# A change to a kernel

A Trainium2 kernel in Tile for eight cores. Each change is traced through the code before it is run; then its result is given, and at the end why.

## The inputs

From the reference program:

~~~python
kernel_name = 'mk_hybrid_d1_jaxref_r8_ca2995'
~~~

The reference program's inputs, by name, type and shape, before any split over the cores:

~~~text
L0_attn_a_x: bfloat16 [4, 1024, 128]
L0_attn_a_Wq: bfloat16 [128, 128]
L0_attn_a_Wk: bfloat16 [128, 128]
L0_attn_a_Wv: bfloat16 [128, 128]
L0_attn_a_Wo: bfloat16 [128, 128]
L0_attn_b_Wq: bfloat16 [128, 128]
L0_attn_b_bq: bfloat16 [128]
L0_attn_b_Wk: bfloat16 [128, 128]
L0_attn_b_bk: bfloat16 [128]
L0_attn_b_Wv: bfloat16 [128, 128]
L0_attn_b_bv: bfloat16 [128]
L0_attn_b_Wa: bfloat16 [16, 128]
L0_attn_b_ba: bfloat16 [16]
L0_attn_b_Wb: bfloat16 [16, 128]
L0_attn_b_bb: bfloat16 [16]
L0_attn_b_conv_q: bfloat16 [128, 1, 4]
L0_attn_b_conv_k: bfloat16 [128, 1, 4]
L0_attn_b_conv_v: bfloat16 [128, 1, 4]
L0_attn_b_Wo: bfloat16 [128, 128]
L0_attn_b_bo: bfloat16 [128]
L0_ffn_gate_w: bfloat16 [128, 8]
L0_ffn_w1: bfloat16 [8, 128, 256]
L0_ffn_w2: bfloat16 [8, 256, 128]
L0_ffn_w3: bfloat16 [8, 128, 256]
~~~

## The kernel

This version passes the check below. Parts that the changes do not touch are left out, as marked.

~~~python
import contextlib
import numpy as np
import ml_dtypes
import concourse.bass as bass
import concourse.tile as tile
from concourse import mybir
BF = mybir.dt.bfloat16
F32 = mybir.dt.float32
FP = mybir.dt.float16
ACT = mybir.ActivationFunctionType
OP = mybir.AluOpType
AX = mybir.AxisListType
def input_shard_spec():
    return {"L0_attn_a_x": (("core_a", "core_b"), None, None)}
def _pack(d, dt):
    offs, cols, o = {}, [], 0
    for k, v in d.items():
        offs[k] = (o, v.shape[1])
        cols.append(v)
        o += v.shape[1]
    return np.concatenate(cols, 1).astype(dt), offs
def _constants():
    bf = {"ident": np.eye(128)}
    cb = np.zeros((128, 512))
# ... lines 25 to 28 left out
    bmq = np.zeros((128, 128))
    bmk = np.zeros((128, 128))
# ... lines 31 to 39 left out
    bf["j8z"] = np.concatenate([np.tile(np.eye(8), (16, 1)), np.zeros((128, 8))], 1)
    rep = np.zeros((128, 128))
    rep[:16] = np.kron(np.eye(16), np.ones((1, 8)))
    bf["rep"] = rep
    se = np.zeros((8, 1024))
    for e in range(8):
        se[e, e * 128:(e + 1) * 128] = 1.0
    f = {"ident": np.eye(128), "j8": np.tile(np.eye(8), (16, 1)),
         "mhalf": np.full((128, 8), -0.5), "half": np.full((128, 8), 0.5), "ee": np.full((128, 8), np.e)}
    km = np.zeros((128, 128))
    qv = np.zeros((128, 1))
    kv = np.zeros((128, 1))
    for j in range(4):
        km[32 * j + 8, 32 * j + 9] = -1.0
# ... lines 54 to 63 left out
def kernel(tc, ins, outs):
    nc = tc.nc
    V, S, G, T = nc.vector, nc.scalar, nc.gpsimd, nc.tensor
# ... lines 67 to 71 left out
    EPS = 1e-5
    pid = nc.sync.partition_id()
    half = pid % 2
    es = contextlib.ExitStack()
    cp = es.enter_context(tc.tile_pool(name="const", bufs=1))
    wp = es.enter_context(tc.tile_pool(name="work", bufs=1))
    sp = es.enter_context(tc.tile_pool(name="small", bufs=4))
    x = [wp.tile([128, 4, 128], BF, name="x%d" % i) for i in range(2)]
    xflat = ins["L0_attn_a_x"][:, :, :].rearrange("b s e -> (b s) e")
    nc.sync.dma_start(out=x[0][:], in_=xflat[bass.ds(half * 512, 512), :].rearrange("(p k) e -> p k e", p=128))
    nc.sync.dma_start(out=x[1][:], in_=xflat[bass.ds(512 - half * 512, 512), :].rearrange("(p k) e -> p k e", p=128))
    cst = cp.tile([128, blob.shape[1]], BF, name="cst")
    wa = [cp.tile([128, 128], BF, name="wa%d" % i) for i in range(4)]
    S.dma_start(out=wa[0][:], in_=ins["L0_attn_a_Wq"][:, :])
    S.dma_start(out=cst[:], in_=cb_d[:, :])
    S.dma_start(out=wa[1][:], in_=ins["L0_attn_a_Wk"][:, :])
    cstf = cp.tile([128, fblob.shape[1]], F32, name="cstf")
    S.dma_start(out=cstf[:], in_=fb_d[:, :])
    S.dma_start(out=wa[2][:], in_=ins["L0_attn_a_Wv"][:, :])
    S.dma_start(out=wa[3][:], in_=ins["L0_attn_a_Wo"][:, :])
    def C(k):
        o, n = offs[k]
        return cst[:, o:o + n]
    def CF(k):
        o, n = foffs[k]
        return cstf[:, o:o + n]
    vv = wp.tile([128, 8, 16, 32], FP, name="vv")
    G.memset(vv[:], 1.0)
    Q = nc.sync
    gw = cp.tile([128, 8], BF, name="gw")
    Q.dma_start(out=gw[:], in_=ins["L0_ffn_gate_w"][:, :])
    w1 = cp.tile([128, 8, 256], BF, name="w1")
    w3 = cp.tile([128, 8, 256], BF, name="w3")
    w2 = cp.tile([128, 8, 2, 128], BF, name="w2")
# ... lines 106 to 108 left out
    sele = cp.tile([8, 1024], BF, name="sele")
    Q.dma_start(out=sele[:], in_=se_d[:, :])
    ctab = cp.tile([128, 32], F32, name="ctab")
    Q.dma_start(out=ctab[:], in_=core_d[bass.ds(pid * 128, 128), :])
    wb = cp.tile([128, 4, 128], BF, name="wb")
    for i, k in enumerate(("Wq", "Wk", "Wv", "Wo")):
        Q.dma_start(out=wb[:, i, :], in_=ins["L0_attn_b_" + k][:, :])
    wab = cp.tile([16, 2, 128], BF, name="wab")
    Q.dma_start(out=wab[:, 0, :], in_=ins["L0_attn_b_Wa"][:, :])
    Q.dma_start(out=wab[:, 1, :], in_=ins["L0_attn_b_Wb"][:, :])
    bias_bf = cp.tile([128, 16], BF, name="bias_bf")
# ... lines 120 to 123 left out
    gbias = cp.tile([16, 2], BF, name="gbias")
    Q.dma_start(out=gbias[:, 0:1], in_=ins["L0_attn_b_ba"][:].unsqueeze(1))
    Q.dma_start(out=gbias[:, 1:2], in_=ins["L0_attn_b_bb"][:].unsqueeze(1))
    brow = cp.tile([1, 3, 128], BF, name="brow")
    for i, k in enumerate(("bq", "bk", "bv")):
        Q.dma_start(out=brow[:, i, :], in_=ins["L0_attn_b_" + k][:].unsqueeze(0))
    borow = cp.tile([1, 128], BF, name="borow")
    Q.dma_start(out=borow[:], in_=ins["L0_attn_b_bo"][:].unsqueeze(0))
    ident = C("ident")
    idt = cp.tile([128, 128], FP, name="idt")
    identh = idt[:]
    nident = cp.tile([128, 128], BF, name="nident")
    ones = cp.tile([128, 128], BF, name="ones")
    G.memset(ones[:], 1.0)
    zer = cp.tile([128, 128], BF, name="zer")
    V.memset(zer[:], 0.0)
    def hot(out, n, w=512):
        for _ in range(n):
            T.matmul(out, lhsT=zer[:], rhs=C("cb")[:, 0:w], start=False, stop=True, skip_group_check=True)
    def ln_stats(srcs, tag):
        n = len(srcs)
        mv = sp.tile([128, n, 2], F32, name="mv", tag="mv" + tag, bufs=1)
        st = sp.tile([128, n, 6], F32, name="bst", tag="bst" + tag, bufs=1)
        for k in range(n):
            V.bn_stats(out=st[:, k, :], in_=srcs[k])
        for k in range(n):
            V.bn_aggr(out=mv[:, k, :], in_=st[:, k, :])
        rs = sp.tile([128, n], F32, name="rs", tag="rs" + tag, bufs=1)
        V.tensor_scalar(out=rs[:], in0=mv[:, :, 1], scalar1=EPS, scalar2=None, op0=OP.add)
        G.tensor_tensor(out=rs[:], in0=rs[:], in1=CF("mhalf")[:, 0:n], op=OP.pow)
        return mv, rs
    def ln_apply(mv, rs, srcs, dsts):
        for k in range(len(srcs)):
            V.tensor_scalar(out=dsts[k], in0=srcs[k], scalar1=mv[:, k, 0:1], scalar2=rs[:, k:k + 1],
                            op0=OP.subtract, op1=OP.mult)
    def layernorm(srcs, dsts, tag, mid=None):
        n = len(srcs)
        mv = sp.tile([128, n, 2], F32, name="mv", tag="mv" + tag, bufs=1)
        for k in range(n):
            st = sp.tile([128, 6], F32, name="bst", tag="bst")
            V.bn_stats(out=st[:], in_=srcs[k])
            V.bn_aggr(out=mv[:, k, :], in_=st[:])
        rs = sp.tile([128, n], F32, name="rs", tag="rs" + tag, bufs=1)
        V.tensor_scalar(out=rs[:], in0=mv[:, :, 1], scalar1=EPS, scalar2=None, op0=OP.add)
        G.tensor_tensor(out=rs[:], in0=rs[:], in1=CF("mhalf")[:, 0:n], op=OP.pow)
# ... lines 169 to 173 left out
    x1 = wp.tile([128, 4, 128], F32, name="x1")
    x2 = wp.tile([128, 4, 128], F32, name="x2")
    wbT = cp.tile([128, 3, 128], BF, name="wbT")
    woT = cp.tile([128, 128], BF, name="woT")
    gateT = cp.tile([128, 2, 128], BF, name="gateT")
    bias = cp.tile([128, 16], F32, name="bias")
    gb = cp.tile([128, 2], F32, name="gb")
    dconv = cp.tile([128, 12, 128], BF, name="dconv")
    be8 = cp.tile([128, 8, 128], BF, name="be8")
    gwf = cp.tile([128, 8], F32, name="gwf")
    xn = [wp.tile([128, 4, 128], FP, name="xn%d" % i) for i in range(2)]
    xnT = [wp.tile([128, 512], FP, name="xnT%d" % i) for i in range(2)]
    wqT = wp.tile([128, 512], FP, name="wqT")
    wkT = wp.tile([128, 512], FP, name="wkT")
    wvT = wp.tile([128, 128], BF, name="wvT")
    qT = [wp.tile([128, 512], FP, name="qT%d" % g) for g in range(4)]
    kT = [wp.tile([128, 1024], FP, name="kT%d" % g) for g in range(4)]
    wopad = wp.tile([128, 4, 4, 32], BF, name="wopad")
    wopT = wp.tile([128, 4, 128], BF, name="wopT")
    oT = wp.tile([128, 4, 512], FP, name="oT")
    recs = wp.tile([128, 4, 16], F32, name="recs")
    with tc.tile_pool(name="attA", bufs=1) as ap, tc.psum_pool(name="psA", bufs=1) as pp, \
            tc.manual_schedule(engines={mybir.EngineType.PE, mybir.EngineType.Activation, mybir.EngineType.DVE, mybir.EngineType.Pool}):
        def misc(shape, dt=F32, name="ms"):
            return pp.tile(shape, dt, name=name, tag="ms", bufs=1)
        def pkt():
            return [pp.tile([128, 512], F32, name="pk%d" % i, tag="pk%d" % i, bufs=1) for i in range(2)]
        def idle(n):
            ps = pp.tile([128, 2, 512], F32, name="sc", tag="sc", bufs=2)
            for _ in range(n):
                T.matmul(ps[:, 0, :], lhsT=zer[:], rhs=C("cb"), start=True, stop=True)
        def trans(i, eng):
            pt = pp.tile([128, 4, 128], FP, name="ptr", tag="sc", bufs=2)
            for k in range(4):
                T.transpose(pt[:, k, :], xn[i][:, k, :], identh)
            if eng is S:
                S.copy(out=xnT[i][:], in_=pt[:])
            else:
                V.tensor_copy(out=xnT[i][:], in_=pt[:])
# ... lines 213 to 219 left out
        ps = misc([128, 512])
        T.matmul(ps[:], lhsT=wa[1][:], rhs=C("cb"), start=True, stop=True)
        S.copy(out=wkT[:], in_=ps[:])
        pk = pkt()
        T.matmul(pk[0][:], lhsT=wa[0][:], rhs=C("cb"), start=True, stop=True)
        S.copy(out=wqT[:], in_=pk[0][:])
        idle(7)
        T.matmul(pk[1][:, 0:128], lhsT=wa[2][:], rhs=ident, start=True, stop=True)
        S.copy(out=wvT[:], in_=pk[1][:, 0:128])
# ... lines 229 to 234 left out
        def kbias(g, km):
            pv = misc([128, 1])
            T.matmul(pv[:], lhsT=CF("km"), rhs=km, start=True, stop=True)
            kb = ap.tile([128, 1], F32, name="kb", tag="kb", bufs=2)
            V.tensor_tensor(out=kb[:], in0=pv[:], in1=CF("kvec"), op=OP.add)
            return kb
        def project0():
            r7 = float(1.0 / np.sqrt(7.0))
            sq = ap.tile([128, 3, 512], FP, name="sq", tag="sq", bufs=2)
            km = ap.tile([128, 3], F32, name="km0")
# ... lines 245 to 268 left out
        def project(g):
# ... lines 270 to 274 left out
            sq = ap.tile([128, 3, 512], FP, name="sq", tag="sq", bufs=2)
            s7 = ap.tile([128, 3, 512], FP, name="s7", tag="s7", bufs=2)
            def square(w, p):
                V.tensor_scalar(out=s7[:, w, :], in0=p, scalar1=float(1.0 / 7.0), scalar2=None, op0=OP.mult)
                V.tensor_tensor(out=sq[:, w, :], in0=p, in1=s7[:, w, :], op=OP.mult)
# ... lines 280 to 288 left out
            km = ap.tile([128, 3], F32, name="km", tag="km", bufs=2)
# ... lines 290 to 302 left out
        def values(i):
            ps = misc([128, 512])
            for kt in range(4):
                T.matmul(ps[:, kt * 128:(kt + 1) * 128], lhsT=xnT[i][:, kt * 128:(kt + 1) * 128], rhs=wvT[:], start=True, stop=True)
            pv = ps[:].rearrange("p (t h d) -> p t h d", t=4, d=8)
            V.tensor_copy(out=vv[:, 4 * i:4 * i + 4, :, 0:8], in_=pv)
            V.tensor_tensor(out=vv[:, 4 * i:4 * i + 4, :, 16:24], in0=pv, in1=vv[:, 4 * i:4 * i + 4, :, 0:8], op=OP.subtract)
            yield
            yield
        def prep_wo():
            ps = misc([128, 4, 128])
            for g in range(4):
                T.matmul(ps[:, g, :], lhsT=wopad[:, g, :, :], rhs=ident, start=True, stop=True)
            V.tensor_copy(out=wopT[:], in_=ps[:])
            yield
            yield
        def prep_b():
# ... lines 320 to 336 left out
            gm = ap.tile([128, 8], F32, name="gm")
# ... lines 338 to 340 left out
        CH = 2
# ... lines 342 to 346 left out
        def finish_group(g):
            asb = asbs[g]
            pd = misc([128, 4, 4])
            for k in range(4):
                T.matmul(pd[:, k, :], lhsT=asb[:, k * 128:(k + 1) * 128], rhs=C("selc"), start=True, stop=True)
            V.reciprocal(out=recs[:, g, :], in_=pd[:].rearrange("p a b -> p (a b)"))
            rh = ap.tile([128, 16, 2], BF, name="rh", tag="rh", bufs=2)
            V.tensor_copy(out=rh[:, :, 0], in_=recs[:, g, :])
            V.tensor_tensor(out=rh[:, :, 1], in0=recs[:, g, :], in1=rh[:, :, 0], op=OP.subtract)
            rx = ap.tile([128, 2, 16, 32], BF, name="rx", tag="rx", bufs=2)
            for i in range(2):
                V.tensor_copy(out=rx[:, i], in_=rh[:, :, i].unsqueeze(2).to_broadcast([128, 16, 32]))
            yield
            yield
            pr = misc([128, 4, 128])
            for k in range(4):
                for i in range(2):
                    T.matmul(pr[:, k, :], lhsT=rx[:, i, 4 * k:4 * k + 4, :].rearrange("p a b -> p (a b)"), rhs=ident,
                             start=(i == 0), stop=(i == 1))
            V.tensor_tensor(out=oT[:, g, :], in0=asb[:], in1=pr[:].rearrange("p a b -> p (a b)"), op=OP.mult)
            yield
        def flush(items):
            for (g, kt, j, pt, idx) in items:
                if (kt, j) == (0, 0):
                    av[g] = pp.tile([128, 512], F32, name="av", tag="av", bufs=1)
                T.matmul(av[g][32 * j:32 * j + 32, :], lhsT=vv[:, kt, 4 * g + j, :], rhs=pt[:, idx, :],
                         start=(kt == 0), stop=(kt == 7), tile_position=(0, 32 * j))
                cur[0] = av[g] if (kt, j) != (7, 3) else None
                if (kt, j) == (7, 3):
                    done.append(g)
                    asbs[g] = ap.tile([128, 512], FP, name="asb", tag="asb", bufs=2)
                    V.tensor_scalar(out=asbs[g][:], in0=av[g][:], scalar1=float(2.0 ** -10), scalar2=None, op0=OP.mult)
# ... lines 379 to 381 left out
        def step():
            while bg:
                try:
                    next(bg[0])
                    started[:] = [1]
                    return
                except StopIteration:
                    bg.pop(0)
                    started.clear()
        def late_k():
            late()
            yield
# ... lines 394 to 396 left out
        for ci, c0 in enumerate(range(0, len(units), CH)):
# ... lines 398 to 402 left out
            ps = pp.tile([128, CH, 512], F32, name="sc", tag="sc", bufs=2)
# ... lines 404 to 406 left out
            pt = ap.tile([128, CH, 512], FP, name="pt", tag="pt", bufs=7)
# ... lines 408 to 424 left out
        po = misc([128, 4, 128])
        for k in range(4):
            for g in range(4):
                T.matmul(po[:, k, :], lhsT=oT[:, g, k * 128:(k + 1) * 128], rhs=wopT[:, g, :], start=(g == 0), stop=(g == 3))
            if k % 2:
                V.tensor_tensor(out=x1[:, k - 1:k + 1, :], in0=po[:, k - 1:k + 1, :], in1=x[0][:, k - 1:k + 1, :], op=OP.add)
    good = wp.tile([128, 65], BF, name="good")
    flag = wp.tile([1, 1], mybir.dt.int32, name="flag")
    G.tensor_copy(out=bias[:, 0:3], in_=bias_bf[:, 0:3])
    G.tensor_copy(out=bias[:, 4:16], in_=bias_bf[:, 4:16])
    for i in range(12):
        G.tensor_scalar(out=dconv[:, i, :], in0=ident, scalar1=bias[:, 4 + i:5 + i], scalar2=1.0, op0=OP.mult, op1=OP.mult)
    for e in range(8):
        G.tensor_scalar(out=be8[:, e, :], in0=C("bo"), scalar1=CF("j8")[:, e:e + 1], scalar2=1.0, op0=OP.mult, op1=OP.mult)
    m2 = [cp.tile([128, 2, 8], F32, name="m2_%d" % i) for i in range(4)]
    for m in m2:
        G.memset(m[:], -3.0e38)
    def ffn(xi, write, tag, m2s):
        with tc.tile_pool(name="ffn" + tag, bufs=1) as ap, tc.psum_pool(name="psF" + tag, bufs=1) as pp, \
                tc.manual_schedule(engines={mybir.EngineType.PE, mybir.EngineType.Activation, mybir.EngineType.DVE, mybir.EngineType.Pool}):
            def misc(shape, dt=F32):
                return pp.tile(shape, dt, name="ms", tag="ms", bufs=2)
            xbT = [ap.tile([128, 256], FP, name="xbT%d" % i) for i in range(2)]
            xr = ap.tile([128, 2, 8, 256], FP, name="xr")
# ... lines 449 to 451 left out
            def up(n):
                hf, e = units[n]
                pa = pp.tile([128, 2, 256], F32, name="pa", tag="pa", bufs=2)
                for f in range(2):
                    T.matmul(pa[:, f, :], lhsT=w1[:, e, f * 128:(f + 1) * 128], rhs=xbT[hf][:], start=True, stop=True)
                sa = ap.tile([128, 2, 256], BF, name="sa", tag="sa", bufs=8)
                S.activation(out=sa[:], in_=pa[:], func=ACT.Silu)
                sas[n] = sa
            def pre(hf):
# ... lines 461 to 466 left out
                xfT = ap.tile([128, 256], F32, name="xfT", tag="xfT", bufs=2)
# ... lines 468 to 472 left out
                xf = ap.tile([128, 2, 128], FP, name="xf", tag="xf", bufs=2)
# ... lines 474 to 478 left out
                lg = ap.tile([128, 2, 8], F32, name="lg", tag="lg", bufs=2)
# ... lines 480 to 482 left out
                m8 = ap.tile([128, 2, 8], F32, name="m8", tag="m8", bufs=2)
                rp = ap.tile([128, 2, 8], F32, name="rp", tag="rp", bufs=2)
                for k in range(2):
                    V.max(out=m8[:, k, :], in_=lg[:, k, :])
                d = ap.tile([128, 2], F32, name="d", tag="d", bufs=2)
                V.tensor_tensor(out=d[:], in0=m8[:, :, 1], in1=m8[:, :, 0], op=OP.subtract)
                V.tensor_tensor(out=d[:], in0=d[:], in1=ln[1][:], op=OP.mult)
                ww = ap.tile([128, 2], F32, name="ww", tag="ww", bufs=2)
                G.tensor_tensor(out=ww[:], in0=CF("ee")[:, 0:2], in1=d[:], op=OP.pow)
# ... lines 492 to 495 left out
                is1 = ap.tile([128, 2, 8], F32, name="is1", tag="is1", bufs=2)
                V.tensor_tensor(out=is1[:], in0=lg[:], in1=m8[:, :, 0:1].to_broadcast([128, 2, 8]), op=OP.is_equal)
                sl = ap.tile([128, 2, 8], F32, name="sl", tag="sl", bufs=2)
                V.tensor_scalar(out=sl[:], in0=rp[:], scalar1=-1.0e38, scalar2=None, op0=OP.is_lt)
                yield
                gg = ap.tile([128, 3, 2], F32, name="gg", tag="gg", bufs=2)
# ... lines 502 to 507 left out
                rt = ap.tile([128, 2, 8], FP, name="rt", tag="rt", bufs=2)
# ... lines 509 to 513 left out
                rtT = ap.tile([8, 256], FP, name="rtT", tag="rtT", bufs=2)
# ... lines 515 to 517 left out
            def route(n, E):
                hf, e = units[n]
                pb = pp.tile([128, 2, 256], F32, name="pb", tag="pb", bufs=3)
                for i in range(2):
                    T.matmul(pb[:, i, :], lhsT=sele[:, (e + i) * 128:(e + i + 1) * 128], rhs=rtTs[hf][:], start=True, stop=True)
                xs = xbT[hf][:].unsqueeze(1).to_broadcast([128, 2, 256])
                if E is None:
                    V.tensor_tensor(out=xr[:, hf, e:e + 2, :], in0=xs, in1=pb[:], op=OP.mult)
                else:
                    rb = ap.tile([128, 2, 256], FP, name="rb", tag="rb", bufs=4)
                    S.copy(out=rb[:], in_=pb[:])
                    E.tensor_tensor(out=xr[:, hf, e:e + 2, :], in0=xs, in1=rb[:], op=OP.mult)
            py = pp.tile([128, 4, 128], F32, name="py", tag="py")
            hs = {}
            def down(n):
                hf, e = units[n]
                h = hs.pop(n)
                for k in range(2):
                    for f in range(2):
                        T.matmul(py[:, 2 * hf + k, :], lhsT=h[:, f, k * 128:(k + 1) * 128], rhs=w2[:, e, f, :],
                                 start=(e == 0 and f == 0 and k == 0 and hf == 0), stop=(e == 7 and f == 1), skip_group_check=True)
                if e == 7:
                    write(hf, py[:, 2 * hf:2 * hf + 2, :])
# ... lines 541 to 550 left out
            next(g1)
            route(0, None)
            up(3)
            route(2, V)
            if tag == "1":
                V.tensor_scalar(out=good[:, 0:64], in0=recs[:].rearrange("p a b -> p (a b)"), scalar1=2048.0, scalar2=None, op0=OP.is_le)
            for n, (hf, e) in enumerate(units):
                pb = pp.tile([128, 2, 256], F32, name="pb", tag="pb", bufs=3)
                for f in range(2):
                    T.matmul(pb[:, f, :], lhsT=w3[:, e, f * 128:(f + 1) * 128], rhs=xr[:, hf, e, :], start=True, stop=True)
                h = ap.tile([128, 2, 256], BF, name="h", tag="h", bufs=3)
                if n % 4 == 3:
                    b16 = ap.tile([128, 2, 256], BF, name="b16", tag="b16", bufs=2)
# ... lines 564 to 577 left out
            if tag == "1":
                pg = misc([1, 64])
                T.matmul(pg[:], lhsT=ones[:, 0:1], rhs=good[:, 0:64], start=True, stop=True)
                cnt = ap.tile([1, 1], F32, name="cnt")
                V.tensor_reduce(out=cnt[:], in_=pg[:], op=OP.add, axis=AX.X)
                V.tensor_scalar(out=flag[:], in0=cnt[:], scalar1=float(128 * 64) - 0.5, scalar2=None, op0=OP.is_lt)
    def w1out(hf, py):
        V.tensor_tensor(out=x2[:, 2 * hf:2 * hf + 2, :], in0=py, in1=x1[:, 2 * hf:2 * hf + 2, :], op=OP.add)
    ffn(x1, w1out, "1", m2[0:2])
    def exact_attention():
        with tc.tile_pool(name="exA", bufs=1) as ap, tc.psum_pool(name="psX", bufs=1) as pp:
            bq = ap.tile([128, 2, 128], F32, name="bqf")
            V.tensor_copy(out=bq[:, 0, :], in_=C("bmq"))
            V.tensor_copy(out=bq[:, 1, :], in_=C("bmk"))
            for g in range(4):
                qf = ap.tile([128, 512], F32, name="qf", tag="qf")
                kf = ap.tile([128, 2, 512], F32, name="kf", tag="kf")
                for w, dst, xs in ((wqT, qf[:], xnT[0]), (wkT, kf[:, 0, :], xnT[0]), (wkT, kf[:, 1, :], xnT[1])):
                    ps = pp.tile([128, 512], F32, name="xp", tag="xp", bufs=2)
                    T.matmul(ps[:], lhsT=w[:, g * 128:(g + 1) * 128], rhs=xs[:], start=True, stop=True)
                    s7 = ap.tile([128, 512], F32, name="s7", tag="xs7", bufs=2)
                    V.tensor_scalar(out=s7[:], in0=ps[:], scalar1=float(1.0 / 7.0), scalar2=None, op0=OP.mult)
                    V.tensor_tensor(out=s7[:], in0=ps[:], in1=s7[:], op=OP.mult)
                    V.tensor_copy(out=dst, in_=ps[:])
                    p2 = pp.tile([128, 512], F32, name="xp", tag="xp", bufs=2)
                    T.matmul(p2[:], lhsT=bq[:, 0 if w is wqT else 1, :], rhs=s7[:], start=True, stop=True)
                    V.tensor_tensor(out=dst, in0=p2[:], in1=dst, op=OP.add)
                for j in range(4):
                    for k in range(4):
                        ps = pp.tile([128, 2, 512], F32, name="xs", tag="xs", bufs=1)
                        for i in range(2):
                            T.matmul(ps[:, i, :], lhsT=qf[32 * j:32 * j + 32, k * 128:(k + 1) * 128], rhs=kf[32 * j:32 * j + 32, i, :],
                                     start=True, stop=True, tile_position=(32 * j, 0))
                        st = ap.tile([128, 3], F32, name="st", tag="xst", bufs=2)
                        p2 = ps[:].rearrange("p a b -> p (a b)")
                        V.tensor_reduce(out=st[:, 0:1], in_=p2, op=OP.max, axis=AX.X)
                        sh = ap.tile([128, 1024], F32, name="sh", tag="xsh", bufs=2)
                        V.tensor_scalar(out=sh[:], in0=p2, scalar1=st[:, 0:1], scalar2=None, op0=OP.subtract)
                        S.activation(out=sh[:], in_=sh[:], func=ACT.Exp, scale=0.125)
                        V.tensor_reduce(out=st[:, 1:2], in_=sh[:], op=OP.add, axis=AX.X)
                        V.reciprocal(out=st[:, 2:3], in_=st[:, 1:2])
                        pb = ap.tile([128, 8, 128], FP, name="pb", tag="xpb", bufs=2)
                        V.tensor_scalar(out=pb[:].rearrange("p a b -> p (a b)"), in0=sh[:], scalar1=st[:, 2:3], scalar2=None, op0=OP.mult)
                        pt = pp.tile([128, 8, 128], FP, name="xt", tag="xt", bufs=1)
                        for t in range(8):
                            T.transpose(pt[:, t, :], pb[:, t, :], identh)
                        pT = ap.tile([128, 8, 128], FP, name="pT", tag="xpT", bufs=2)
                        V.tensor_copy(out=pT[:], in_=pt[:])
                        pv = pp.tile([128, 128], F32, name="xv", tag="xv", bufs=1)
                        for t in range(8):
                            T.matmul(pv[32 * j:32 * j + 32, :], lhsT=vv[:, t, 4 * g + j, :], rhs=pT[:, t, :], start=(t == 0), stop=(t == 7),
                                     tile_position=(0, 32 * j))
                        V.tensor_copy(out=oT[32 * j:32 * j + 32, g, k * 128:(k + 1) * 128], in_=pv[32 * j:32 * j + 32, :])
            po = pp.tile([128, 4, 128], F32, name="xo", tag="xo", bufs=1)
            for k in range(4):
                for g in range(4):
                    T.matmul(po[:, k, :], lhsT=oT[:, g, k * 128:(k + 1) * 128], rhs=wopT[:, g, :], start=(g == 0), stop=(g == 3))
            V.tensor_tensor(out=x1[:], in0=po[:], in1=x[0][:], op=OP.add)
        ffn(x1, w1out, "x", m2[0:2])
    fv = nc.values_load(flag[0:1, 0:1], min_val=0, max_val=1)
    with tc.If(fv > 0):
        exact_attention()
    x3 = wp.tile([128, 4, 128], F32, name="x3")
    CC, NT, SG, J = 8, 64, 8, 8
    with tc.tile_pool(name="attB", bufs=1) as ap, tc.psum_pool(name="psB", bufs=1) as pp, \
            tc.manual_schedule(engines={mybir.EngineType.DVE, mybir.EngineType.Pool}):
        def pj(shape=[128, 512], dt=F32):
            return pp.tile(shape, dt, name="pj", tag="pj", bufs=3)
        def pc(shape, dt=F32):
            return pp.tile(shape, dt, name="pc", tag="pc", bufs=2)
        def tok(t):
            return t.rearrange("p (s j t) -> p s j t", s=SG, j=J)
        def col(t):
            return t.rearrange("p (t j s) -> p s j t", t=CC, j=J)
        def tcv(t):
            return t.rearrange("p (t c) -> p t c", t=CC)
        NN = ap.tile([128, NT, 16], BF, name="NN")
        xb = ap.tile([128, 4, 128], FP, name="xb")
# ... lines 656 to 661 left out
        xbT = ap.tile([128, 512], FP, name="xbTb")
        edge = ap.tile([128, 4], FP, name="edge")
        halo = ap.tile([128, 8, 4], FP, name="halo")
        u = ap.tile([128, 3, 515], BF, name="u")
        qkr = [ap.tile([128, 512], F32, name="qkr%d" % i) for i in range(2)]
        qkv = [ap.tile([128, 512], FP if i < 2 else BF, name="qkv%d" % i) for i in range(3)]
        aT = ap.tile([128, 512], F32, name="aT")
        bT = ap.tile([128, 512], F32, name="bT")
        hx = ap.tile([128, 4], FP, name="hx")
        pt = pj([128, 4, 128], FP)
        for k in range(4):
            T.transpose(pt[:, k, :], xb[:, k, :], identh)
        V.tensor_copy(out=edge[:, 0:2], in_=pt[:, 2:4, 127])
        V.tensor_copy(out=edge[:, 2:4], in_=pt[:, 0:2, 0])
        V.tensor_copy(out=xbT[:].rearrange("p (c k) -> p k c", k=4), in_=pt[:])
# ... lines 677 to 680 left out
        flags = ap.tile([128, 2], F32, name="flags")
        V.tensor_reduce(out=flags[:], in_=ctab[:, 0:16].rearrange("p (a b) -> p a b", a=2), op=OP.add, axis=AX.X)
# ... lines 683 to 686 left out
        hp = ap.tile([128, 4, 8], F32, name="hp")
# ... lines 688 to 690 left out
        hs = ap.tile([128, 4], F32, name="hs")
        V.tensor_reduce(out=hs[:], in_=hp[:], op=OP.add, axis=AX.X)
        V.tensor_copy(out=hx[:], in_=hs[:])
        ph = pc([128, 3, 4])
        hu = ap.tile([128, 3, 4], F32, name="hu")
# ... lines 696 to 698 left out
        S.activation(out=hu[:], in_=ph[:], func=ACT.Silu)
        V.tensor_scalar(out=u[:, :, 0:2], in0=hu[:, :, 0:2], scalar1=flags[:, 0:1], scalar2=None, op0=OP.mult)
        V.tensor_scalar(out=u[:, :, 514:515], in0=hu[:, :, 2:3], scalar1=flags[:, 1:2], scalar2=None, op0=OP.mult)
        def conv(i, dst):
            ps = pj()
            for t in range(4):
                T.matmul(ps[:], lhsT=dconv[:, 4 * i + t, :], rhs=u[:, i, t:t + 512], start=(t == 0), stop=(t == 3))
            S.activation(out=col(dst), in_=tok(ps[:]), func=ACT.Silu)
        for i, dst in ((0, aT), (1, bT)):
# ... lines 708 to 713 left out
        X0 = ap.tile([128, CC, NT], F32, name="X0")
        S.copy(out=X0[:].rearrange("p t c -> p (t c)"), in_=qkv[2][:])
        V.tensor_scalar(out=aT[:], in0=aT[:], scalar1=0.5, scalar2=0.5, op0=OP.mult, op1=OP.add)
        dec = ap.tile([128, CC * 576], F32, name="dec")
        def decv(o):
            return dec[:, (CC - 1 - o) * 512:(CC - 1 - o) * 512 + (CC - o) * NT]
        V.tensor_scalar(out=decv(0), in0=bT[:], scalar1=0.5, scalar2=0.5, op0=OP.mult, op1=OP.add)
        nrm = ap.tile([128, 2, 4], F32, name="nrm")
        nhl = ap.tile([128, 2, 2, 4], BF, name="nhl")
        pn = pc([128, 2, 4])
        def norm_a(i):
            sq = ap.tile([128, 512], BF, name="sqb", tag="sqb", bufs=2)
            V.tensor_tensor(out=sq[:], in0=qkr[i][:], in1=qkr[i][:], op=OP.mult)
            for k in range(4):
                T.matmul(pn[:, i, k:k + 1], lhsT=sq[:, k * 128:(k + 1) * 128], rhs=ones[:, 0:1], start=True, stop=True)
        def norm_b(i):
            V.tensor_copy(out=nrm[:, i], in_=pn[:, i])
            G.tensor_tensor(out=nrm[:, i], in0=nrm[:, i], in1=CF("half")[:, 0:4], op=OP.pow)
        def norm_c(i):
            V.tensor_scalar(out=nrm[:, i], in0=nrm[:, i], scalar1=1e-6, scalar2=None, op0=OP.add)
            V.reciprocal(out=nrm[:, i], in_=nrm[:, i])
            V.tensor_copy(out=nhl[:, i, 0], in_=nrm[:, i])
            V.tensor_tensor(out=nhl[:, i, 1], in0=nrm[:, i], in1=nhl[:, i, 0], op=OP.subtract)
            ps = pj([128, 4, 128])
            for k in range(4):
                for w in range(2):
                    T.matmul(ps[:, k, :], lhsT=nhl[:, i, w, k:k + 1].to_broadcast([128, 128]), rhs=ident, start=(w == 0), stop=(w == 1))
            return ps
        def norm_d(i, ps):
            V.tensor_tensor(out=qkv[i][:], in0=qkr[i][:], in1=ps[:].rearrange("p a b -> p (a b)"), op=OP.mult)
        gam = ap.tile([128, 512], F32, name="gam")
        t1 = ap.tile([128, NT, 8], F32, name="t1")
        def decstep(o):
            V.tensor_tensor(out=decv(o), in0=aT[:, o * NT:], in1=decv(o - 1)[:, 0:(CC - o) * NT], op=OP.mult)
        def gamstep(t):
            V.tensor_tensor(out=gam[:, t * NT:(t + 1) * NT], in0=gam[:, (t - 1) * NT:t * NT], in1=aT[:, t * NT:(t + 1) * NT], op=OP.mult)
# ... lines 750 to 759 left out
        V.tensor_copy(out=gam[:, 0:NT], in_=aT[:, 0:NT])
# ... lines 761 to 765 left out
        A = ap.tile([128, CC, 512], FP, name="A")
        X1 = ap.tile([128, CC, NT], FP, name="X1")
        DKK = ap.tile([128, CC, 512], FP, name="DKK")
        QB = ap.tile([128, 8, 512], FP, name="QB")
        prs = {}
        def gram_a(o):
            n = (CC - o) * NT
            pr = ap.tile([128, 512], FP, name="pr", tag="pr", bufs=4)
            V.tensor_tensor(out=pr[:, 0:n], in0=k[:, o * NT:], in1=k[:, 0:n], op=OP.mult)
            ps = pj()
            T.matmul(ps[:, 0:n], lhsT=C("bo"), rhs=pr[:, 0:n], start=True, stop=True)
            prs[o] = ps
        def gram_b(o):
            n = (CC - o) * NT
            V.tensor_tensor(out=A[:, o, 0:n], in0=prs.pop(o)[:, 0:n], in1=decv(o), op=OP.mult)
# ... lines 781 to 785 left out
        V.tensor_tensor(out=X1[:].rearrange("p t c -> p (t c)"), in0=gam[:], in1=k, op=OP.mult)
# ... lines 787 to 793 left out
        def subst(E, Xw, dt, tag):
            for i in range(CC - 1):
                n = CC - 1 - i
                tmp = ap.tile([128, CC - 1, NT], dt, name="tmp", tag="tmp" + tag, bufs=2)
                E.tensor_tensor(out=tmp[:, 0:n], in0=A[:, 1:CC - i, i * NT:(i + 1) * NT],
                                in1=Xw[:, i:i + 1].to_broadcast([128, n, NT]), op=OP.mult)
                E.tensor_tensor(out=Xw[:, i + 1:], in0=Xw[:, i + 1:], in1=tmp[:, 0:n], op=OP.subtract)
        subst(G, X0, F32, "g")
        subst(V, X1, FP, "v")
        W = X1
        DK = ap.tile([128, CC, NT], FP, name="DK")
        V.tensor_tensor(out=DK[:], in0=dec[:].rearrange("p (t x) -> p t x", x=576)[:, :, 0:NT], in1=tcv(k), op=OP.mult)
        TV = ap.tile([128, CC, NT], BF, name="TV")
        MM = ap.tile([128, NT, 8], BF, name="MM")
        W2 = W[:].rearrange("p t c -> p (t c)")
        TV2 = TV[:].rearrange("p t c -> p (t c)")
        def outer(lhs, other, dt):
            acc = pp.tile([128, NT, 8], F32, name="pacc", tag="pacc", bufs=2)
            for e in range(8):
                ps = pj()
                T.matmul(ps[:], lhsT=be8[:, e, :], rhs=lhs, start=True, stop=True)
                if e % 2 == 0:
                    pm = ap.tile([128, 2, CC, NT], dt, name="pm", tag="pm", bufs=3)
                if e in (0, 4):
                    V.tensor_tensor(out=pm[:, e % 2], in0=tcv(ps[:]), in1=other, op=OP.mult)
                else:
                    eb = ap.tile([128, 512], dt, name="eb", tag="eb", bufs=4)
# ... lines 821 to 828 left out
        V.tensor_tensor(out=MM[:], in0=t1[:], in1=acc[:], op=OP.subtract)
        G.tensor_copy(out=TV[:], in_=X0[:])
        EM = [ap.tile([128, SG, 128], BF, name="EM%d" % j) for j in range(J)]
        def expand(dst, src, E=V):
            E.tensor_tensor(out=dst.rearrange("p s (h e) -> p s h e", e=8), in0=src.unsqueeze(2).to_broadcast([128, SG, 16, 8]),
                            in1=C("bo").rearrange("p (h e) -> p h e", e=8).unsqueeze(1).to_broadcast([128, SG, 16, 8]), op=OP.mult)
        def emx(j, E=V):
            expand(EM[j][:], MM[:, j * SG:(j + 1) * SG, :], E)
# ... lines 837 to 839 left out
        V.tensor_copy(out=NN[:, :, 8:16], in_=acc[:])
# ... lines 841 to 849 left out
        po = pp.tile([128, 512], F32, name="po", tag="po", bufs=1)
        def out_a(o, a, b):
            n = (CC - o) * NT
            pr = ap.tile([128, 512], BF, name="pr2", tag="pr", bufs=4)
            V.tensor_tensor(out=pr[:, 0:n], in0=a[:, o * NT:], in1=b[:, 0:n], op=OP.mult)
            ps = pj()
            T.matmul(ps[:, 0:n], lhsT=C("bo"), rhs=pr[:, 0:n], start=True, stop=True)
            prs[o] = ps
        def out_b(o, idm, start, stop):
            n = (CC - o) * NT
            ob = ap.tile([128, 512], BF, name="ob", tag="ob", bufs=3)
            V.tensor_tensor(out=ob[:, 0:n], in0=prs.pop(o)[:, 0:n], in1=DKK[:, o, 0:n], op=OP.mult)
            T.matmul(po[:, o * NT:], lhsT=idm, rhs=ob[:, 0:n], start=start, stop=stop, skip_group_check=True)
        PS = ap.tile([128, 2, SG, 16], BF, name="PS")
# ... lines 864 to 871 left out
        EPt = ap.tile([128, SG, 128], BF, name="EPt")
        EP = ap.tile([128, SG, 128], BF, name="EP")
        Ssg = ap.tile([128, SG + 1, 8], BF, name="Ssg")
# ... lines 875 to 881 left out
        for hf in range(2):
            ps = pp.tile([128, 4, 128], F32, name="pep", tag="pacc", bufs=2)
# ... lines 884 to 889 left out
        def seg_chain(n):
            for s in range(n):
                ps = pc([128, 8])
                T.matmul(ps[:], lhsT=ident, rhs=Pend[:, s, 8:16], start=True, stop=False, skip_group_check=True)
                T.matmul(ps[:], lhsT=EP[:, s, :], rhs=Ssg[:, s, :], start=False, stop=True, skip_group_check=True)
                S.copy(out=Ssg[:, s + 1, :], in_=ps[:])
        seg_chain(SG)
        rec = ap.tile([128, 8, 8], BF, name="rec")
# ... lines 898 to 905 left out
        rpx = ap.tile([128, 8, 8], F32, name="rpx")
        V.tensor_tensor(out=rpx[:], in0=rec[:].rearrange("p r f -> p f r"), in1=ctab[:, 0:8].unsqueeze(1).to_broadcast([128, 8, 8]), op=OP.mult)
        s0 = ap.tile([128, 8], F32, name="s0")
        V.tensor_reduce(out=s0[:], in_=rpx[:], op=OP.add, axis=AX.X)
        V.tensor_copy(out=Ssg[:, 0, :], in_=s0[:])
        seg_chain(SG - 1)
        Sall = ap.tile([128, 8, J, SG], BF, name="Sall")
        z = ap.tile([128, 512], BF, name="z")
        pz = pp.tile([128, 512], F32, name="pz", tag="pacc", bufs=2)
        pzv = pz[:].rearrange("p (t j s) -> p j t s", t=CC, j=J)
        for j in range(J):
# ... lines 917 to 924 left out
            zp = ap.tile([128, 8, CC, SG], BF, name="zp", tag="zp", bufs=3)
# ... lines 926 to 929 left out
        S.copy(out=z[:], in_=pz[:])
        zg = ap.tile([128, 512], BF, name="zg")
        out_a(0, z[:], W2)
        out_a(1, z[:], W2)
        V.tensor_tensor(out=zg[:], in0=pz[:], in1=gam[:], op=OP.mult)
# ... lines 935 to 940 left out
        OT = ap.tile([128, 512], BF, name="OT")
        V.tensor_copy(out=tok(OT[:]), in_=col(po[:]))
        pf = pp.tile([128, 4, 128], F32, name="pf", tag="pacc", bufs=2)
# ... lines 944 to 948 left out
    mine = wp.tile([128, 4, 128], BF, name="mine")
    every = [wp.tile([128, 8, 256], BF, name="every%d" % i) for i in range(2)]
    of = outs[0][:, :, :].rearrange("b s e -> (b s) e").rearrange("(r p k) e -> p r k e", p=128, k=4)
    def w2out(hf, py):
        m = mine[:, 2 * hf:2 * hf + 2, :]
        V.tensor_tensor(out=m, in0=py, in1=x3[:, 2 * hf:2 * hf + 2, :], op=OP.add)
        with tc.collective(replica_groups=[list(range(8))], shared_outs=[every[hf][:]], sems=1) as cc:
            (rv,) = cc.sems
            cc.remote_dma_broadcast_einops(every[hf][:], m.rearrange("p a b -> p (a b)"), remote_sem=rv, repeat="R p f -> S p R f")
            cc.wait_inc(rv, 16, acquire=[every[hf][:]])
        for i in range(2):
            (S if hf and i else nc.sync).dma_start(out=of[:, 4 * i:4 * i + 4, 2 * hf:2 * hf + 2, :].rearrange("p r k e -> p r (k e)"),
                                                   in_=every[hf][:, 4 * i:4 * i + 4, :])
# ... lines 962 to 964 left out
~~~

## The check

Each version is built for the chip and then run in the instruction-level simulator with its race detector on. The run must end, and the outputs must be finite and agree with the reference within bounds. A version can fail by a data race, a semaphore race, a deadlock, NaN or inf, wrong values, a read of memory that it has not written, or a refusal by the build. The simulator fills memory that was never written with NaN and refuses most reads of bytes that still belong to an earlier tile. Tile gives a tile its slot at its first write; tiles of one tag take their slots in the order in which the code first writes them, while other ready work may be reordered; a deadlock over slots is found when the kernel is built.

## Change 1, to the kernel above

~~~diff
--- before.py
+++ after.py
@@ -45,7 +45,7 @@
     for e in range(8):
         se[e, e * 128:(e + 1) * 128] = 1.0
     f = {"ident": np.eye(128), "j8": np.tile(np.eye(8), (16, 1)),
-         "mhalf": np.full((128, 8), -0.5), "half": np.full((128, 8), 0.5), "ee": np.full((128, 8), np.e)}
+         "mhalf": np.full((128, 8), -0.5), "half": np.full((128, 8), 0.5), "ee": np.full((128, 8), np.e), "one": np.ones((128, 1))}
     km = np.zeros((128, 128))
     qv = np.zeros((128, 1))
     kv = np.zeros((128, 1))
@@ -76,7 +76,7 @@
     cp = es.enter_context(tc.tile_pool(name="const", bufs=1))
     wp = es.enter_context(tc.tile_pool(name="work", bufs=1))
     sp = es.enter_context(tc.tile_pool(name="small", bufs=4))
-    x = [wp.tile([128, 4, 128], BF, name="x%d" % i) for i in range(2)]
+    x = [wp.tile([128, 4, 128], BF, name="xin%d" % i) for i in range(2)]
     xflat = ins["L0_attn_a_x"][:, :, :].rearrange("b s e -> (b s) e")
     nc.sync.dma_start(out=x[0][:], in_=xflat[bass.ds(half * 512, 512), :].rearrange("(p k) e -> p k e", p=128))
     nc.sync.dma_start(out=x[1][:], in_=xflat[bass.ds(512 - half * 512, 512), :].rearrange("(p k) e -> p k e", p=128))
@@ -192,6 +192,9 @@
     wopT = wp.tile([128, 4, 128], BF, name="wopT")
     oT = wp.tile([128, 4, 512], FP, name="oT")
     recs = wp.tile([128, 4, 16], F32, name="recs")
+    good = wp.tile([128, 64], BF, name="good")
+    ngood = wp.tile([128, 1], F32, name="ngood")
+    flag = wp.tile([1, 1], mybir.dt.int32, name="flag")
     with tc.tile_pool(name="attA", bufs=1) as ap, tc.psum_pool(name="psA", bufs=1) as pp, \
             tc.manual_schedule(engines={mybir.EngineType.PE, mybir.EngineType.Activation, mybir.EngineType.DVE, mybir.EngineType.Pool}):
         def misc(shape, dt=F32, name="ms"):
@@ -349,13 +352,17 @@
             pd = misc([128, 4, 4])
             for k in range(4):
                 T.matmul(pd[:, k, :], lhsT=asb[:, k * 128:(k + 1) * 128], rhs=C("selc"), start=True, stop=True)
-            V.reciprocal(out=recs[:, g, :], in_=pd[:].rearrange("p a b -> p (a b)"))
+            V.tensor_scalar(out=recs[:, g, :], in0=pd[:].rearrange("p a b -> p (a b)"), scalar1=float(2.0 ** -12), scalar2=None, op0=OP.max)
+            V.reciprocal(out=recs[:, g, :], in_=recs[:, g, :])
             rh = ap.tile([128, 16, 2], BF, name="rh", tag="rh", bufs=2)
             V.tensor_copy(out=rh[:, :, 0], in_=recs[:, g, :])
             V.tensor_tensor(out=rh[:, :, 1], in0=recs[:, g, :], in1=rh[:, :, 0], op=OP.subtract)
             rx = ap.tile([128, 2, 16, 32], BF, name="rx", tag="rx", bufs=2)
             for i in range(2):
                 V.tensor_copy(out=rx[:, i], in_=rh[:, :, i].unsqueeze(2).to_broadcast([128, 16, 32]))
+            if g == 3:
+                V.tensor_scalar(out=good[:], in0=recs[:].rearrange("p a b -> p (a b)"), scalar1=2048.0, scalar2=None, op0=OP.is_le, op1=OP.add,
+                                accum_out=ngood[:])
             yield
             yield
             pr = misc([128, 4, 128])
@@ -422,14 +429,89 @@
             step()
         for _ in finish_group(3):
             pass
-        po = misc([128, 4, 128])
-        for k in range(4):
-            for g in range(4):
-                T.matmul(po[:, k, :], lhsT=oT[:, g, k * 128:(k + 1) * 128], rhs=wopT[:, g, :], start=(g == 0), stop=(g == 3))
-            if k % 2:
-                V.tensor_tensor(out=x1[:, k - 1:k + 1, :], in0=po[:, k - 1:k + 1, :], in1=x[0][:, k - 1:k + 1, :], op=OP.add)
-    good = wp.tile([128, 65], BF, name="good")
-    flag = wp.tile([1, 1], mybir.dt.int32, name="flag")
+        for h in range(2):
+            po = pp.tile([128, 2, 128], F32, name="po", tag="pk%d" % h, bufs=1)
+            for k in range(2):
+                for g in range(4):
+                    T.matmul(po[:, k, :], lhsT=oT[:, g, (2 * h + k) * 128:(2 * h + k + 1) * 128], rhs=wopT[:, g, :], start=(g == 0), stop=(g == 3))
+            if h == 0:
+                pg = misc([1, 1])
+                T.matmul(pg[:], lhsT=ngood[:], rhs=CF("one"), start=True, stop=True)
+                V.tensor_scalar(out=flag[:], in0=pg[:], scalar1=float(128 * 64) - 0.5, scalar2=None, op0=OP.is_lt)
+            V.tensor_tensor(out=x1[:, 2 * h:2 * h + 2, :], in0=po[:], in1=x[0][:, 2 * h:2 * h + 2, :], op=OP.add)
+    def exact_attention():
+        with tc.tile_pool(name="exA", bufs=1) as ap, tc.psum_pool(name="psX", bufs=1) as pp:
+            def xp(shape=[128, 512]):
+                return pp.tile(shape, F32, name="xp", tag="xp", bufs=2)
+            bq = ap.tile([128, 2, 128], F32, name="bqf")
+            V.tensor_copy(out=bq[:, 0, :], in_=C("bmq"))
+            V.tensor_copy(out=bq[:, 1, :], in_=C("bmk"))
+            wf = ap.tile([128, 2, 512], F32, name="wf")
+            xfT = ap.tile([128, 2, 512], F32, name="xfT")
+            for i in range(2):
+                ps = xp()
+                T.matmul(ps[:], lhsT=wa[i][:], rhs=C("cb"), start=True, stop=True)
+                V.tensor_copy(out=wf[:, i, :], in_=ps[:])
+                xf = ap.tile([128, 4, 128], F32, name="xf%d" % i)
+                xs = [x[i][:, k, :] for k in range(4)]
+                ln_apply(*ln_stats(xs, "x%d" % i), xs, [xf[:, k, :] for k in range(4)])
+                ps = xp([128, 4, 128])
+                for k in range(4):
+                    T.transpose(ps[:, k, :], xf[:, k, :], CF("ident"))
+                V.tensor_copy(out=xfT[:, i, :], in_=ps[:].rearrange("p a b -> p (a b)"))
+            qk = ap.tile([128, 3, 512], F32, name="qk")
+            s7 = ap.tile([128, 512], F32, name="xs7")
+            wg = ap.tile([128, 2, 128], F32, name="wg")
+            qs = ap.tile([128, 128], F32, name="qs")
+            vs = ap.tile([128, 8, 4, 32], FP, name="vs")
+            with tc.For_i(0, 4) as g:
+                V.tensor_copy(out=vs[:], in_=vv[:, :, bass.ds(g * 4, 4), :])
+                V.tensor_copy(out=wg[:], in_=wf[:, :, bass.ds(g * 128, 128)])
+                for w in range(3):
+                    ps = xp()
+                    T.matmul(ps[:], lhsT=wg[:, min(w, 1), :], rhs=xfT[:, w // 2, :], start=True, stop=True)
+                    V.tensor_scalar(out=s7[:], in0=ps[:], scalar1=float(1.0 / 7.0), scalar2=None, op0=OP.mult)
+                    V.tensor_tensor(out=s7[:], in0=ps[:], in1=s7[:], op=OP.mult)
+                    V.tensor_copy(out=qk[:, w, :], in_=ps[:])
+                    p2 = xp()
+                    T.matmul(p2[:], lhsT=bq[:, min(w, 1), :], rhs=s7[:], start=True, stop=True)
+                    V.tensor_tensor(out=qk[:, w, :], in0=p2[:], in1=qk[:, w, :], op=OP.add)
+                with tc.For_i(0, 4) as k:
+                    V.tensor_copy(out=qs[:], in_=qk[:, 0, bass.ds(k * 128, 128)])
+                    for j in range(4):
+                        ps = pp.tile([128, 2, 512], F32, name="xs", tag="xs", bufs=1)
+                        for i in range(2):
+                            T.matmul(ps[:, i, :], lhsT=qs[32 * j:32 * j + 32, :], rhs=qk[32 * j:32 * j + 32, 1 + i, :],
+                                     start=True, stop=True, tile_position=(32 * j, 0))
+                        st = ap.tile([128, 3], F32, name="st", tag="xst", bufs=2)
+                        p2 = ps[:].rearrange("p a b -> p (a b)")
+                        V.tensor_reduce(out=st[:, 0:1], in_=p2, op=OP.max, axis=AX.X)
+                        sh = ap.tile([128, 1024], F32, name="sh", tag="xsh", bufs=2)
+                        V.tensor_scalar(out=sh[:], in0=p2, scalar1=st[:, 0:1], scalar2=None, op0=OP.subtract)
+                        S.activation(out=sh[:], in_=sh[:], func=ACT.Exp, scale=0.125)
+                        V.tensor_reduce(out=st[:, 1:2], in_=sh[:], op=OP.add, axis=AX.X)
+                        V.reciprocal(out=st[:, 2:3], in_=st[:, 1:2])
+                        pb = ap.tile([128, 8, 128], FP, name="pb", tag="xpb", bufs=2)
+                        V.tensor_scalar(out=pb[:].rearrange("p a b -> p (a b)"), in0=sh[:], scalar1=st[:, 2:3], scalar2=None, op0=OP.mult)
+                        pt = pp.tile([128, 8, 128], FP, name="xt", tag="xt", bufs=1)
+                        for t in range(8):
+                            T.transpose(pt[:, t, :], pb[:, t, :], identh)
+                        pT = ap.tile([128, 8, 128], FP, name="pT", tag="xpT", bufs=2)
+                        V.tensor_copy(out=pT[:], in_=pt[:])
+                        pv = pp.tile([128, 128], F32, name="xv", tag="xv", bufs=1)
+                        for t in range(8):
+                            T.matmul(pv[32 * j:32 * j + 32, :], lhsT=vs[:, t, j, :], rhs=pT[:, t, :],
+                                     start=(t == 0), stop=(t == 7), tile_position=(0, 32 * j))
+                        V.tensor_copy(out=oT[32 * j:32 * j + 32, bass.ds(g, 1), bass.ds(k * 128, 128)].rearrange("p a d -> p (a d)"),
+                                      in_=pv[32 * j:32 * j + 32, :])
+            po = pp.tile([128, 4, 128], F32, name="xo", tag="xo", bufs=1)
+            for k in range(4):
+                for g in range(4):
+                    T.matmul(po[:, k, :], lhsT=oT[:, g, k * 128:(k + 1) * 128], rhs=wopT[:, g, :], start=(g == 0), stop=(g == 3))
+            V.tensor_tensor(out=x1[:], in0=po[:], in1=x[0][:], op=OP.add)
+    fv = nc.values_load(flag[0:1, 0:1], min_val=0, max_val=1)
+    with tc.If(fv > 0, preferred_fallthrough_block=False):
+        exact_attention()
     G.tensor_copy(out=bias[:, 0:3], in_=bias_bf[:, 0:3])
     G.tensor_copy(out=bias[:, 4:16], in_=bias_bf[:, 4:16])
     for i in range(12):
@@ -552,8 +634,6 @@
             route(0, None)
             up(3)
             route(2, V)
-            if tag == "1":
-                V.tensor_scalar(out=good[:, 0:64], in0=recs[:].rearrange("p a b -> p (a b)"), scalar1=2048.0, scalar2=None, op0=OP.is_le)
             for n, (hf, e) in enumerate(units):
                 pb = pp.tile([128, 2, 256], F32, name="pb", tag="pb", bufs=3)
                 for f in range(2):
@@ -575,68 +655,9 @@
                 if n >= 1:
                     down(n - 1)
             down(15)
-            if tag == "1":
-                pg = misc([1, 64])
-                T.matmul(pg[:], lhsT=ones[:, 0:1], rhs=good[:, 0:64], start=True, stop=True)
-                cnt = ap.tile([1, 1], F32, name="cnt")
-                V.tensor_reduce(out=cnt[:], in_=pg[:], op=OP.add, axis=AX.X)
-                V.tensor_scalar(out=flag[:], in0=cnt[:], scalar1=float(128 * 64) - 0.5, scalar2=None, op0=OP.is_lt)
     def w1out(hf, py):
         V.tensor_tensor(out=x2[:, 2 * hf:2 * hf + 2, :], in0=py, in1=x1[:, 2 * hf:2 * hf + 2, :], op=OP.add)
     ffn(x1, w1out, "1", m2[0:2])
-    def exact_attention():
-        with tc.tile_pool(name="exA", bufs=1) as ap, tc.psum_pool(name="psX", bufs=1) as pp:
-            bq = ap.tile([128, 2, 128], F32, name="bqf")
-            V.tensor_copy(out=bq[:, 0, :], in_=C("bmq"))
-            V.tensor_copy(out=bq[:, 1, :], in_=C("bmk"))
-            for g in range(4):
-                qf = ap.tile([128, 512], F32, name="qf", tag="qf")
-                kf = ap.tile([128, 2, 512], F32, name="kf", tag="kf")
-                for w, dst, xs in ((wqT, qf[:], xnT[0]), (wkT, kf[:, 0, :], xnT[0]), (wkT, kf[:, 1, :], xnT[1])):
-                    ps = pp.tile([128, 512], F32, name="xp", tag="xp", bufs=2)
-                    T.matmul(ps[:], lhsT=w[:, g * 128:(g + 1) * 128], rhs=xs[:], start=True, stop=True)
-                    s7 = ap.tile([128, 512], F32, name="s7", tag="xs7", bufs=2)
-                    V.tensor_scalar(out=s7[:], in0=ps[:], scalar1=float(1.0 / 7.0), scalar2=None, op0=OP.mult)
-                    V.tensor_tensor(out=s7[:], in0=ps[:], in1=s7[:], op=OP.mult)
-                    V.tensor_copy(out=dst, in_=ps[:])
-                    p2 = pp.tile([128, 512], F32, name="xp", tag="xp", bufs=2)
-                    T.matmul(p2[:], lhsT=bq[:, 0 if w is wqT else 1, :], rhs=s7[:], start=True, stop=True)
-                    V.tensor_tensor(out=dst, in0=p2[:], in1=dst, op=OP.add)
-                for j in range(4):
-                    for k in range(4):
-                        ps = pp.tile([128, 2, 512], F32, name="xs", tag="xs", bufs=1)
-                        for i in range(2):
-                            T.matmul(ps[:, i, :], lhsT=qf[32 * j:32 * j + 32, k * 128:(k + 1) * 128], rhs=kf[32 * j:32 * j + 32, i, :],
-                                     start=True, stop=True, tile_position=(32 * j, 0))
-                        st = ap.tile([128, 3], F32, name="st", tag="xst", bufs=2)
-                        p2 = ps[:].rearrange("p a b -> p (a b)")
-                        V.tensor_reduce(out=st[:, 0:1], in_=p2, op=OP.max, axis=AX.X)
-                        sh = ap.tile([128, 1024], F32, name="sh", tag="xsh", bufs=2)
-                        V.tensor_scalar(out=sh[:], in0=p2, scalar1=st[:, 0:1], scalar2=None, op0=OP.subtract)
-                        S.activation(out=sh[:], in_=sh[:], func=ACT.Exp, scale=0.125)
-                        V.tensor_reduce(out=st[:, 1:2], in_=sh[:], op=OP.add, axis=AX.X)
-                        V.reciprocal(out=st[:, 2:3], in_=st[:, 1:2])
-                        pb = ap.tile([128, 8, 128], FP, name="pb", tag="xpb", bufs=2)
-                        V.tensor_scalar(out=pb[:].rearrange("p a b -> p (a b)"), in0=sh[:], scalar1=st[:, 2:3], scalar2=None, op0=OP.mult)
-                        pt = pp.tile([128, 8, 128], FP, name="xt", tag="xt", bufs=1)
-                        for t in range(8):
-                            T.transpose(pt[:, t, :], pb[:, t, :], identh)
-                        pT = ap.tile([128, 8, 128], FP, name="pT", tag="xpT", bufs=2)
-                        V.tensor_copy(out=pT[:], in_=pt[:])
-                        pv = pp.tile([128, 128], F32, name="xv", tag="xv", bufs=1)
-                        for t in range(8):
-                            T.matmul(pv[32 * j:32 * j + 32, :], lhsT=vv[:, t, 4 * g + j, :], rhs=pT[:, t, :], start=(t == 0), stop=(t == 7),
-                                     tile_position=(0, 32 * j))
-                        V.tensor_copy(out=oT[32 * j:32 * j + 32, g, k * 128:(k + 1) * 128], in_=pv[32 * j:32 * j + 32, :])
-            po = pp.tile([128, 4, 128], F32, name="xo", tag="xo", bufs=1)
-            for k in range(4):
-                for g in range(4):
-                    T.matmul(po[:, k, :], lhsT=oT[:, g, k * 128:(k + 1) * 128], rhs=wopT[:, g, :], start=(g == 0), stop=(g == 3))
-            V.tensor_tensor(out=x1[:], in0=po[:], in1=x[0][:], op=OP.add)
-        ffn(x1, w1out, "x", m2[0:2])
-    fv = nc.values_load(flag[0:1, 0:1], min_val=0, max_val=1)
-    with tc.If(fv > 0):
-        exact_attention()
     x3 = wp.tile([128, 4, 128], F32, name="x3")
     CC, NT, SG, J = 8, 64, 8, 8
     with tc.tile_pool(name="attB", bufs=1) as ap, tc.psum_pool(name="psB", bufs=1) as pp, \
~~~

### Trace

1. Hunks, in order.
 - Constants: `f` gains `"one"`, shape [128,1], so `fblob` and `cstf` grow by one F32 column.
 - Inputs: the tiles of `x` are renamed `xin0` and `xin1` in pool `work`.
 - New `work` tiles before attA: `good` [128,64] BF, `ngood` [128,1] F32, `flag` [1,1] int32.
 - `finish_group`: a clamp into `recs`, an in-place reciprocal, and for g == 3 a comparison with `accum_out=ngood[:]`.
 - Tail of attA: `po` is split over tags `pk0` and `pk1`; `pg` [1,1] takes tag `ms`; `flag` is written there.
 - `exact_attention` is rewritten with two `For_i` loops. The `values_load` and the `If` move ahead of the bias work and `ffn`.
 - `ffn`: the `good` write and the counting block go. The old `exact_attention`, its `ffn(x1, w1out, "x", ...)` and the old `If` go.

2. Constant `one`. `_pack` derives offsets from `v.shape[1]`, and `CF("one")` slices by them, so later entries shift consistently. `cstf` takes its width from `fblob.shape[1]`, and the DMA fills the whole tile. The new operand is F32, [128,1], and loaded.

3. Rename. Default tags come from names. Before, `x[1]` and the residual `x1` were both named "x1" in `wp` with bufs=1, so they shared one slot. Does the new code need both? `exact_attention` reads `x[1][:, k, :]` for its statistics after `x1` has been written at the attA tail. Under the old name those bytes would belong to `x1`. With `xin1` the slot is separate: 4·128·2 = 1024 bytes more per partition. `x[0]` is read at the tail under `xin0`. No stale read arises here.

4. `recs` and the reciprocal. `V.tensor_scalar(out=recs[:, g, :], in0=pd..., scalar1=2^-12, op0=OP.max)` reads PSUM and writes F32 SBUF. `V.reciprocal` then reads what that wrote on the same engine. The Trainium skill's VectorE page warns that the drain alone does not make such a read safe; Tile emits the semaphores from its tracked accesses to `recs`, so the pair is ordered. For pd above 2^-12 the value is the old reciprocal. Below it the result is 4096, finite, and 4096 > 2048 still marks the row bad.

5. The `accum_out` form. For g == 3, `recs[:]` is read whole: 4·16 = 64 values. Are groups 0 to 2 written? Each `finish_group` writes its slice before its first yield. The scheduling lines 408 to 424 are partly left out, but the printed tail runs `finish_group(3)` to the end after the stepping. The old code likewise needed oT of every group right after this. Is a BF `out` a low-precision sum? The per-partition sum goes to `ngood`, which is F32, and is at most 64. The elements in `good` are 0 or 1. `scalar2=None` with `op1=OP.add` leaves op1 to name the accumulation; nothing printed contradicts that reading.

6. PSUM at the tail. Tags in attA: `sc` is [128,2,512] F32, two banks times bufs=2, four banks; `pk0`, `pk1`, `av` and `ms` take one each, eight in all. `po` is 2·128·4 = 1024 bytes, within a bank. No new tag appears.

7. Tail trip h=0. Eight matmuls, k=0,1 and g=0..3, fill `pk0`, `start` at g=0. For column tiles k=0 and k=1 the second `start` clears bits of the bank after k=0's group has ended, so no partial sum is lost. `pg` then takes `ms`, last held by `pr` of `finish_group(3)`; its reader, the `oT` multiply, precedes in VectorE order and is itself needed by `po`. So PE waits on work already ahead of it. Could a cycle form? VectorE then does `flag`, then x1[:,0:2]. Trip h=1: matmuls into `pk1`, for columns 256 to 511, then x1[:,2:4]. Every wait points backward in both program orders. PE writes `pk1` while VectorE reads `pk0`: separate banks.

8. `pg`: lhsT `ngood` [128,1] and rhs `one` [128,1], both F32, K=128, giving [1,1]. The sum of 128·64 = 8192 is exact. `is_lt` 8191.5 gives 0 when all are good. `flag` int32 goes to SBUF, and `values_load` follows its write.

9. Removed readers. The old `good` was 65 wide; the printed uses took 0:64 only and are gone. `cnt` and the `pg` of `ffn` leave together. No explicit semaphore is removed. Calling `ffn` once after the `If` gives the exact path its repaired `x1`, so the second `ffn` is unnecessary; `m2` is memset before `ffn`.

10. The exact branch, built whether or not it is taken. PSUM: `xp` 2, `xs` 2, `xt` 1 (8·128·2 = 2048 bytes), `xv` 1, `xo` 1: seven banks. SBUF is about 41 KiB in a pool opened after attA closes; the total cannot be formed from printed lines.

11. Branch arithmetic. `wf[:, i]` repeats the projections `wqT` and `wkT` from `wa[0]`, `wa[1]`. For w=0,1,2, `min(w,1)` is 0,1,1 and `w // 2` is 0,0,1: q on half 0, k on half 0, k on half 1. The transposes of `xf` use F32 input, F32 `CF("ident")` and F32 PSUM. The moving output is 512 columns, one bank.

12. Loops. g=0: `vs` copies heads 0 to 3, `wg` columns 0 to 127. g=2: heads 8 to 11. g=3: heads 12 to 15, columns 384 to 511. k=3 reads q columns 384 to 511. The output slice `ds(g,1)`, `ds(k*128,128)` stays inside [4,512]. Dynamic offsets sit on VectorE copies; matmuls read fixed tiles. Do slots jam at j=0..3? `xs`, `xt`, `xv` each have a VectorE reader that precedes the next trip's write. `xs` row tiles differ by j, yet the reader of `xs` lies between, as the bufs=1 slot demands. `ln_stats` tags `mvx0` and the like are small and written before reads.

13. The `If` placement. It follows the end of attA's pools, and `x1` and `oT` written inside are tracked tiles. Left-out parts of `ffn`, `project` and `_constants` do not decide any point above.

14. Weighing. No certain fault was found. The riskiest new access is the late read of `x[1]`, closed by the name `"xin%d"`. The remaining doubts are build ones: the nested `For_i` inside `If` and the accumulator operand form. A pass is forecast.

Verdict before the run: it passes the check (chance of passing: 75 in 100).

### Result

The version passed the check.

## Why change 1 passed

A near version deadlocked:

~~~text
concourse.bass_interp.DeadlockException: Deadlock detected!
Tile x1_165 (needed by I-1054, InstTensorTensor from kernel.py::441) is waiting for a slot of tag 'x1' (without tag= or offset=, a tile's tag is its name) of pool 'work' (bufs=1); all of that tag's slots are held by x1_106.
If the tiles on a line above must be live at the same time, raise bufs= for their tag or give some of them another tag.
Core 0, ins I-1064, InstTensorTensor from kernel.py::441 deadlocked waiting for instruction I-1054, InstTensorTensor from kernel.py::441 to start in instruction I-1064
[cut]
~~~

From that version to this one:

~~~diff
--- before.py
+++ after.py
@@ -77,5 +77,5 @@
     wp = es.enter_context(tc.tile_pool(name="work", bufs=1))
     sp = es.enter_context(tc.tile_pool(name="small", bufs=4))
-    x = [wp.tile([128, 4, 128], BF, name="x%d" % i) for i in range(2)]
+    x = [wp.tile([128, 4, 128], BF, name="xin%d" % i) for i in range(2)]
     xflat = ins["L0_attn_a_x"][:, :, :].rearrange("b s e -> (b s) e")
     nc.sync.dma_start(out=x[0][:], in_=xflat[bass.ds(half * 512, 512), :].rearrange("(p k) e -> p k e", p=128))
~~~

The change could most easily have broken at the one slot of tag `x1` in pool `work` (bufs=1). A tile without `tag=` or `offset=` takes its name as tag. Named `"x%d" % i`, the second input tile is "x1", the same tag as the residual `x1 = wp.tile([128, 4, 128], F32, name="x1")`.

The new `exact_attention` reads `x[i][:, k, :]` for i = 1, through `ln_stats` and `ln_apply`, after the tail has written `x1[:, 2 * h:2 * h + 2, :]`. The input tile must therefore stay live past the residual's first write, and that write waits for a slot that is released only after the later read.

The near version's message shows this: `x1_165`, needed by I-1054, an InstTensorTensor, waits for a slot of tag 'x1' held by `x1_106`. Counted from the hunk header `+429`, line 441 is the residual add into `x1`; I-1064, from the same line, waits for I-1054, so I-1054 is its first trip. The only line that differs renames the inputs to `"xin%d"`, giving each its own tag. The rule comes from the message.

In the kernel before the change no printed line reads `x[1]` after the residual's first write: the old exact path used `xnT[1]` and `x[0]`, so the slot could be handed over.

On a chip. No chip run of this version is shown, and a pass in the simulator leaves that open.

The trace in hindsight. Step 3 decided it: it found the shared tag, the late read of `x[1]` and the rename that separates them. Its account of the old name is false: "those bytes would belong to `x1`". Tile does not hand the slot over while a read is outstanding; the near version stopped in a deadlock, and no stale read occurred.

Step 6's "`pk0`, `pk1`, `av` and `ms` take one each, eight in all" recounts correctly (4 + 4), as does step 10's seven banks (2+2+1+1+1). Step 5 rested partly on left-out scheduling lines.

The pass settles that the build accepts the nested `For_i` inside the `If` and the `accum_out` form. It does not show the exact branch's values, as no printed output says the branch was taken.

To carry over. To carry over, the rule is this: when a change adds a later read of a tile, check whether another tile of the same tag in the same pool, where that tag has one slot (bufs=1), is first written before that read; if so, the write waits for a slot that the read keeps held.
